# A change to a kernel

A Trainium2 kernel in raw Bass for eight cores. Each change is traced through the code before it is run; then its result is given, and at the end why.

## The inputs

From the reference program:

~~~python
kernel_name = 'mk_sandwich_d1_jaxref_1024_83c07e'
def setup_inputs(seed: int = 0):
    np.random.seed(seed)
    _w = jnp.asarray
    def _L0_attn_setup():
        import jax, jax.numpy as jnp
        import numpy as np
        D_MODEL = 1024
        NUM_HEADS = 16
        WINDOW = 128
        DISP = WINDOW // 2
        SHIFTED = True
        NEG = -9000000000000000.0
        def _create_mask(w):
            m = np.ones((w, w), dtype=np.float32)
            m[:DISP, -DISP:] = 0.0
            m[-DISP:, :DISP] = 0.0
            return jnp.asarray(m)
        key = jax.random.key(seed)
        ks = jax.random.split(key, 5)
        b, s, d = (4, 8192, D_MODEL)
        sc = 1.0 / np.sqrt(d)
        return {'x': jax.random.normal(ks[0], (b, s, d), jnp.float32), 'w_qkv': jax.random.normal(ks[1], (d, 3 * d), jnp.float32) * sc, 'b_qkv': jax.random.normal(ks[2], (3 * d,), jnp.float32) * 0.02, 'w_o': jax.random.normal(ks[3], (d, d), jnp.float32) * sc, 'b_o': jax.random.normal(ks[4], (d,), jnp.float32) * 0.02}
    _L0_attn_in = _L0_attn_setup()
    def _L0_ffn_setup():
        import jax, jax.numpy as jnp
        import numpy as np
        B, S, D = (2, 2048, 1024)
        I = 512
        E = 16
        TOP_K = 2
        def _mlp(x, wg, wu, wd):
            return jnp.einsum('bsi,id->bsd', jax.nn.silu(x @ wg) * (x @ wu), wd)
        key = jax.random.key(seed)
        ks = jax.random.split(key, 10)
        sc_d = 1.0 / np.sqrt(D)
        sc_i = 1.0 / np.sqrt(I)
        return {'x': jax.random.normal(ks[0], (B, S, D), dtype=jnp.float32), 'gate_w': jax.random.normal(ks[1], (D, E), dtype=jnp.float32) * sc_d, 'gate_b': jnp.zeros((E,), dtype=jnp.float32), 'shared_wg': jax.random.normal(ks[2], (D, I), dtype=jnp.float32) * sc_d, 'shared_wu': jax.random.normal(ks[3], (D, I), dtype=jnp.float32) * sc_d, 'shared_wd': jax.random.normal(ks[4], (I, D), dtype=jnp.float32) * sc_i, 'experts_wg': jax.random.normal(ks[5], (E, D, I), dtype=jnp.float32) * sc_d, 'experts_wu': jax.random.normal(ks[6], (E, D, I), dtype=jnp.float32) * sc_d, 'experts_wd': jax.random.normal(ks[7], (E, I, D), dtype=jnp.float32) * sc_i}
    _L0_ffn_in = _L0_ffn_setup()
    _d = {
        "L0_attn_x": _L0_attn_in["x"],
        "L0_attn_w_qkv": _L0_attn_in["w_qkv"],
        "L0_attn_b_qkv": _L0_attn_in["b_qkv"],
        "L0_attn_w_o": _L0_attn_in["w_o"],
        "L0_attn_b_o": _L0_attn_in["b_o"],
        "L0_ffn_gate_w": _L0_ffn_in["gate_w"],
        "L0_ffn_gate_b": _L0_ffn_in["gate_b"],
        "L0_ffn_shared_wg": _L0_ffn_in["shared_wg"],
        "L0_ffn_shared_wu": _L0_ffn_in["shared_wu"],
        "L0_ffn_shared_wd": _L0_ffn_in["shared_wd"],
        "L0_ffn_experts_wg": _L0_ffn_in["experts_wg"],
        "L0_ffn_experts_wu": _L0_ffn_in["experts_wu"],
        "L0_ffn_experts_wd": _L0_ffn_in["experts_wd"],
    }
    _x0 = _d["L0_attn_x"]
    _d["L0_attn_x"] = jax.random.normal(jax.random.fold_in(jax.random.key(seed), 1), (8, 4096, 1024), dtype=_x0.dtype)
    del _x0
    return _d
~~~

## The kernel

This version passes the check below. Parts that the changes do not touch are left out, as marked.

~~~python
from contextlib import ExitStack
import numpy as np
import concourse.bass as bass
import concourse.mybir as mybir
F32 = mybir.dt.float32
HALF = mybir.dt.float16
I32 = mybir.dt.int32
U8 = mybir.dt.uint8
NPHALF = np.float16
AF = mybir.ActivationFunctionType
ALU = mybir.AluOpType
AX = mybir.AxisListType
D = 1024
NE = 16
DI = 512
NQ = 2
ST = 128 * NQ
NSEG = 2 * NQ
NSLOT = 4
# ... lines 20 to 29 stand in the diff
NOB = 3
def build(ntok):
    nc = bass.Bass("TRN2", target_bir_lowering=False)
    NT = ntok // 128
# ... lines 34 to 39 stand in the diff
    wo = nc.dram_tensor("wo", [D, D], F32, kind="ExternalInput")
    gatew = nc.dram_tensor("gatew", [D, NE], F32, kind="ExternalInput")
    swg = nc.dram_tensor("swg", [D, DI], F32, kind="ExternalInput")
    swu = nc.dram_tensor("swu", [D, DI], F32, kind="ExternalInput")
    swd = nc.dram_tensor("swd", [DI, D], F32, kind="ExternalInput")
    ewg = nc.dram_tensor("ewg", [NE, D, DI], F32, kind="ExternalInput")
    ewu = nc.dram_tensor("ewu", [NE, D, DI], F32, kind="ExternalInput")
    ewd = nc.dram_tensor("ewd", [NE, DI, D], F32, kind="ExternalInput")
    bqk = nc.dram_tensor("bqk", [128, 16], F32, kind="ExternalInput")
# ... lines 49 to 55 stand in the diff
    z2h = nc.dram_tensor("z2h", [ntok, D], HALF)
    yh = nc.dram_tensor("yh", [NTILE * 128, D], F32)
    scr = nc.dram_tensor("scr", [NE + 1, 128, NCH * 512], HALF)
    ctx = ExitStack()
# ... lines 60 to 71 stand in the diff
    oh2 = sb("oh2", [128, NT, NE], HALF)
    gw1 = sb("gw1", [128, NT], F32)
    gw2 = sb("gw2", [128, NT], F32)
# ... lines 75 to 77 left out
    idx = sb("idx", [128, NJ], I32)
    t_slot = sb("t_slot", [128, NJ], I32)
    t_src = sb("t_src", [128, NJ], I32)
    t_flag = sb("t_flag", [128, NJ], I32)
# ... lines 82 to 88 left out
    st4 = sb("st4", [128, 6], F32)
    nm4, rstd4, nmr4 = st4[:, 0:2], st4[:, 2:4], st4[:, 4:6]
    ids = cst[:, 0:128]
# ... lines 92 to 107 stand in the diff
    z1_tm = sb("z1_tm", [128, 2, D], HALF, ctx_a)
    z1_fm = sb("z1_fm", [128, 8, ST], HALF, ctx_a)
    qf = sb("qf", [128, 8, ST], HALF, ctx_a)
    kf = sb("kf", [128, 8, ST], HALF, ctx_a)
    vt = sb("vt", [128, NQ, D], HALF, ctx_a)
    of = sb("of", [128, 8, ST], HALF, ctx_a)
    ctx_f = ExitStack()
    bobf = sb("bobf", [128, D], F32, ctx_f)
    ctx_f.close()
    z2_tm = sb("z2_tm", [128, 2, D], HALF, ctx_a)
    sm = sb("sm", [128, 2, 512], F32, ctx_a)
    psb = sb("psb", [128, 2, 512], HALF, ctx_a)
    pts = sb("pts", [128, 2, 512], HALF, ctx_a)
    bvm = sb("bvm", [128, 8, 128], HALF, ctx_a)
    bobs = sb("bobs", [128, D], HALF, ctx_a)
    esel = sb("esel", [128, 128], HALF, ctx_a)
    gatew_sb = sb("gatew_sb", [128, 8, NE], HALF, ctx_a)
    bqk_sb = sb("bqk_sb", [128, 16], F32, ctx_a)
    bqk8 = sb("bqk8", [128, 8], F32, ctx_a)
    bvc = sb("bvc", [128, 8], F32, ctx_a)
    mx = sb("mx", [128, 2, 8], F32, ctx_a)
    ssum = sb("ssum", [128, 8], F32, ctx_a)
    rr = sb("rr", [128, 8], F32, ctx_a)
    glr = sb("glr", [128, 2, GB * NQ, NE], F32, ctx_a)
    gl = sb("gl", [128, GB * NQ, NE], F32, ctx_a)
    ge = sb("ge", [128, GB * NQ, NE], F32, ctx_a)
    m1 = sb("m1", [128, GB * NQ], F32, ctx_a)
    m2 = sb("m2", [128, GB * NQ], F32, ctx_a)
    mi = sb("mi", [128, GB * NQ], F32, ctx_a)
# ... lines 137 to 153 stand in the diff
    posf = sb("posf", [128, 2, NT], F32, ctx_r)
    til_i = sb("til_i", [128, 2, NT], I32, ctx_r)
    row_i = sb("row_i", [128, 2, NT], I32, ctx_r)
    til_f = sb("til_f", [128, 2, NT], F32, ctx_r)
    row_f = sb("row_f", [128, 2, NT], F32, ctx_r)
    ej = sb("ej", [128, NJ], F32, ctx_r)
# ... lines 160 to 165 stand in the diff
    ob = sb("ob", [128, NOB, D], F32, ctx_y)
    sb("slot_room", [128, NCH * 1024], U8, ctx_y)
    y1b = sb("y1b", [128, NYB, D], F32, ctx_y)
    y2b = sb("y2b", [128, NYB, D], F32, ctx_y)
    ctx_y.close()
    psa = ctx.enter_context(nc.psum_tensor("PSA", [128, 8, 512], F32))
    PS = psa.ap()
    PSH = psa.ap().bitcast(HALF)
# ... lines 174 to 178 left out
    s_conv0 = sem("s_conv0")
    s_conv1 = sem("s_conv1")
    s_x = [sem(f"s_xld{i}") for i in range(NX)]
    s_x2st = [sem(f"s_x2st{i}") for i in range(4)]
    s_z2st = [sem("s_z2st0"), sem("s_z2st1")]
    s_w0 = [sem(f"s_w0_{i}") for i in range(NSLOT)]
    s_wg = [sem(f"s_wg{i}") for i in range(NSLOT)]
    s_wd = [sem(f"s_wd{i}") for i in range(NSLOT)]
    s_zg = [sem(f"s_zg{i}") for i in range(4)]
    s_cvs = sem("s_cvs")
    s_shw = sem("s_shw")
    s_yst = [sem(f"s_yst{i}") for i in range(3)]
    s_y1 = [sem(f"s_y1_{i}") for i in range(NYB)]
    s_y2 = [sem(f"s_y2_{i}") for i in range(NYB)]
    s_x2l = [sem(f"s_x2l{i}") for i in range(NXB)]
# ... lines 194 to 206 left out
    s_ix = sem("s_ix")
# ... lines 208 to 212 left out
    s_su = sem("s_su")
    s_sd = sem("s_sd")
# ... lines 215 to 228 left out
    s_sgs = sem("s_sgs")
# ... lines 230 to 240 left out
    s_oh = sem("s_oh")
    s_tbl = sem("s_tbl")
    s_idx = sem("s_idx")
# ... lines 244 to 247 left out
    s_sh = sem("s_sh")
# ... lines 249 to 261 left out
    def prog_gpsimd(gp):
# ... lines 263 to 289 left out
        for r in range(2):
            gp.wait_ge(s_z2st[r], 16 * (NT // 2))
        gp.wait_ge(s_idx, 1)
        for j in range(NTILE):
            if j >= 4:
                gp.wait_ge(s_zt, j - 3)
            gp.indirect_dma_start(
                out=zt[:, j % 4, :], out_offset=None, in_=z2h[:, :],
                in_offset=bass.IndirectOffsetOnAxis(ap=idx[:, j:j + 1], axis=0)).then_inc(s_zg[j % 4], 16)
# ... lines 299 to 309 left out
        for t in range(NT):
# ... lines 311 to 314 left out
            gp.wait_ge(s_x2l[t % NXB], 16 * n_of(t, NXB))
            gp.tensor_tensor(out=ob[:, t % NOB, :], in0=ob[:, t % NOB, :], in1=x2b[:, t % NXB, :],
                             op=ALU.add).then_inc(s_fin, 1)
    def prog_sync(sp):
# ... lines 319 to 323 left out
        sp.dma_start(out=cst[:, :], in_=consth[:, :]).then_inc(s_cst, 16)
        sp.dma_start(out=bqk_sb[:, :], in_=bqk[:, :]).then_inc(s_cst, 16)
        load_x(2)
        load_x(3)
        sp.dma_start(out=cf[:, :], in_=constf[:, :]).then_inc(s_bias, 16)
        sp.dma_start(out=gbb[:, :], in_=gbrow.ap().broadcast_to([128, NE])).then_inc(s_bias, 16)
        sp.dma_start(out=bvc[:, :], in_=bvcol[:, :]).then_inc(s_bias, 16)
        sp.dma_start(out=bobf[0:1, :], in_=borow[:, :]).then_inc(s_bias, 16)
        sp.dma_start(out=bobf[32:33, :], in_=borow[:, :]).then_inc(s_bias, 16)
        for t in range(4, NX):
            load_x(t)
        for t in range(NT):
# ... lines 336 to 342 stand in the diff
            sp.dma_start(out=x2h[128 * t:128 * (t + 1), :], in_=xr[:, t % NX, :]
                         ).then_inc(s_x2st[t % 4], 16)
            sp.wait_ge(s_z2, t + 1)
            sp.dma_start(out=z2h[128 * t:128 * (t + 1), :], in_=z2_tm[:, t % 2, :]
                         ).then_inc(s_z2st[t % 2], 16)
            if t + NX < NT:
                sp.wait_ge(s_x2st[t % 4], 16 * n_of(t, 4))
                load_x(t + NX)
        sp.wait_ge(s_wo, NT)
        for r in range(4):
# ... lines 353 to 361 stand in the diff
        r_flag = sp.alloc_register("r_flag")
        def reload(j, lo, hi):
            sp.reg_load(r_src, t_src[0:1, j:j + 1])
# ... lines 365 to 367 left out
            v_dst = sp.snap(r_dst, min_val=0, max_val=NSLOT - 1)
            v_flag = sp.snap(r_flag, min_val=0, max_val=1)
            ld = sp.dma_start(
                out=wslot[:, bass.ds(v_dst, 1), 2 * lo:2 * hi].rearrange("p a f -> p (a f)").bitcast(HALF),
                in_=scr[bass.ds(v_src, 1), :, lo:hi].rearrange("a p f -> (a p) f"),
# ... lines 373 to 380 left out
        for j in range(NSTEP + 1):
            if j < NSTEP:
                sp.wait_ge(s_up, j + 1)
                reload(j, 0, 16 * 512).then_inc(s_wg[j % NSLOT], 16)
            if j >= 1:
                sp.wait_ge(s_dn, j)
                reload(j - 1, 16 * 512, NCH * 512).then_inc(s_wd[(j - 1) % NSLOT], 16)
        def load_x2(t):
            sp.dma_start(out=x2b[:, t % NXB, :], in_=x2h[128 * t:128 * (t + 1), :]
                         ).then_inc(s_x2l[t % NXB], 16)
# ... lines 391 to 400 left out
    def prog_tensor(pe):
        def mm8(out, lhs, rhs):
            last = None
            for kc in range(8):
                last = pe.matmul(out, lhs(kc), rhs(kc), start=(kc == 0), stop=(kc == 7))
            return last
        def z1_tr(g, q):
# ... lines 408 to 418 left out
            for c in range(8):
                last = pe.transpose(PSH[:, 4, 128 * c:128 * c + 128],
                                    z1_tm[:, t % 2, 128 * c:128 * c + 128], ids)
            last.then_inc(s_tr1, 1)
        def qk(g, c):
# ... lines 424 to 429 left out
            for which in range(2):
                off = 1024 * which + 128 * c
                last = mm8(PS[:, c % 2, ST * which:ST * which + ST],
                           lambda kc: wqkv_sb[:, kc, off:off + 128], lambda kc: z1_fm[:, kc, :])
            last.then_inc(s_qk, 1)
# ... lines 435 to 443 left out
        def scores(g, p):
# ... lines 445 to 448 left out
            for ci in range(2):
                c = 2 * p + ci
                for s in range(NSEG):
# ... lines 452 to 455 left out
                    last = pe.matmul(PS[64:128, b, o:o + 64],
# ... lines 457 to 459 left out
            last.then_inc(s_s, 1)
        def p_tr(g, p):
# ... lines 462 to 472 left out
            for blk in range(4):
                last = pe.transpose(PSH[:, 4, 128 * blk:128 * blk + 128],
                                    psb[:, p % 2, 128 * blk:128 * blk + 128], ids)
            last.then_inc(s_pt, 1)
        def pv(g, p, parity):
# ... lines 478 to 485 left out
            for ci in range(2):
                c = 2 * p + ci
                for s in range(parity, NSEG, 2):
                    tq = s // 2
                    for hp in range(2):
                        last = pe.matmul(
# ... lines 492 to 497 left out
            last.then_inc(s_pva if parity == 0 else s_pv, 1)
        def out_proj(t, jh):
# ... lines 500 to 510 left out
            for c in range(8):
                last = pe.matmul(PS[:, 6 + jh, :], of[:, c, 128 * q:128 * q + 128],
                                 wo_sb[:, c, 512 * jh:512 * jh + 512], start=False,
                                 stop=(c == 7))
            if jh == 1:
                last.then_inc(s_wo, 1)
        def z2_tr(t):
# ... lines 518 to 521 left out
            elif q == 0:
# ... lines 523 to 526 left out
            for c in range(8):
                last = pe.transpose(PSH[:, 4, 128 * c:128 * c + 128],
                                    z2_tm[:, t % 2, 128 * c:128 * c + 128], ids)
            last.then_inc(s_tr2, 1)
        def gate(g):
            pe.wait_ge(s_yfm, NQ * (g + 1))
            pe.wait_ge(s_x2, NQ * (g + 1))
            if g == 0:
                pe.wait_ge(s_gw, 16)
# ... lines 536 to 542 stand in the diff
        z1_tr(0, 1)
        pe.wait_ge(s_wqkv, 64)
# ... lines 545 to 548 left out
        for i in range(NG + 1):
# ... lines 550 to 619 left out
            if i == 0:
                pe.wait_ge(s_bvm, 1)
                pe.wait_ge(s_wo_ld, 16)
                for jh in range(2):
# ... lines 624 to 657 stand in the diff
            pe.wait_ge(s_zg[j % 4], 16 * n_of(j, 4))
# ... lines 659 to 665 stand in the diff
            last.then_inc(s_zt, 1)
        def weights_of(j):
            pe.reg_load(r_slot, t_slot[0:1, j:j + 1])
            return pe.snap(r_slot, min_val=0, max_val=NSLOT - 1)
        def chunk(v_slot, i):
            ch = wslot[:, bass.ds(v_slot, 1), 1024 * i:1024 * (i + 1)]
# ... lines 672 to 674 left out
        def up_first(j, v_slot):
            pe.wait_ge(s_zfm, j + 1)
            if j < NSLOT:
                for s in range(j + 1):
                    pe.wait_ge(s_w0[s], 16)
            else:
                pe.wait_ge(s_wg[(j - NSLOT) % NSLOT], 16 * n_of(j - NSLOT, NSLOT))
# ... lines 682 to 692 left out
        def up_second(j, v_slot):
            for k in range(4, 8):
                for which in range(2):
                    mm = pe.matmul(PS[:, 2 + 2 * (j % 2) + which, :],
                                   zfm[:, j % 2, 128 * k:128 * k + 128],
                                   chunk(v_slot, 8 * which + k), start=False, stop=(k == 7))
                    pe.free_register(address_of(mm))
            mm.then_inc(s_up, 1)
        def h_tr(j):
# ... lines 702 to 704 left out
            for i in range(4):
                last = pe.transpose(PSH[:, 1, 128 * i:128 * i + 128],
                                    hb[:, j % 2, 128 * i:128 * i + 128], ids)
            last.then_inc(s_ht, 1)
        def down(j, v_slot):
            pe.wait_ge(s_hfm, j + 1)
            if j >= NSLOT:
                pe.wait_ge(s_wd[(j - NSLOT) % NSLOT], 16 * n_of(j - NSLOT, NSLOT))
            if j >= 1:
                pe.wait_ge(s_yd, j)
                pe.wait_ge(s_ya, j)
            else:
                pe.wait_ge(s_idx, 1)
            for half in range(2):
                for i in range(4):
                    mm = pe.matmul(PS[:, 6 + half, :], hfm[:, j % 2, 128 * i:128 * i + 128],
# ... lines 721 to 724 left out
        def forget(v_slot, first):
            n = int(first.name.split("_")[-1])
            pe.free_register(bass.RegisterHandle(f"PE_tmp_{n - 2}", pe.engine))
            pe.free_register(v_slot.val)
# ... lines 729 to 745 left out
        for r in range(NSLOT):
            pe.wait_ge(s_wg[r], 16 * n_of(NSTEP - 1 - (NSTEP - 1 - r) % NSLOT, NSLOT))
            pe.wait_ge(s_wd[r], 16 * n_of(NSTEP - 1 - (NSTEP - 1 - r) % NSLOT, NSLOT))
# ... lines 749 to 765 stand in the diff
            act.wait_ge(s_var[stage], t + 1)
            act.activation(out=rs, in_=mva[:, k, 1:2], func=AF.Ln, bias=epsc[:, 0:1], scale=1.0)
# ... lines 768 to 778 left out
        def ln2(t):
            ps = PS[:, 6:8, :].rearrange("p a b -> p (a b)")
            norm(1, t, rsa[:, 2 + t % 2:3 + t % 2], nma[:, 2 + t % 2:3 + t % 2], ps, ps
                 ).then_inc(s_t2, 1)
        def ln3(t):
            if t >= 2:
                act.wait_ge(s_z2st[t % 2], 16 * (t // 2))
# ... lines 786 to 788 left out
        def copy(out, src):
            return act.activation(out=out, in_=src, func=AF.Identity, bias=0.0, scale=1.0)
        def z1_evac(t):
            act.wait_ge(s_tr1, t + 1)
            if t % 2 == 0 and t >= 2:
                act.wait_ge(s_v, 2 * t)
            copy(z1_fm[:, :, 128 * (t % 2):128 * (t % 2) + 128],
# ... lines 796 to 802 stand in the diff
            if g >= 1:
                act.wait_ge(s_s, 4 * (g - 1) + c // 2 + 1)
            act.activation(out=qf[:, c, :], in_=PS[:, c % 2, 0:ST], func=AF.Identity,
                           bias=bqk8[:, c:c + 1], scale=0.125).then_inc(s_qkev, 1)
            act.activation(out=kf[:, c, :], in_=PS[:, c % 2, ST:2 * ST], func=AF.Identity,
                           bias=bqk_sb[:, 8 + c:9 + c], scale=1.0).then_inc(s_qkev, 1)
        def v_evac(g, vi):
# ... lines 810 to 812 left out
            copy(vt[:, vi // 2, 512 * (vi % 2):512 * (vi % 2) + 512], PS[:, vi % 2, :]
# ... lines 814 to 826 left out
        def logits(g):
# ... lines 828 to 832 left out
            copy(glr[:, n % 2, q0:q0 + NQ, :],
                 PS[:, 6, 0:NQ * NE].rearrange("p (q e) -> p q e", e=NE)).then_inc(s_gl, 1)
# ... lines 835 to 850 left out
        for i in range(NG + 1):
# ... lines 852 to 909 left out
            if nxt:
                v_evac(i + 1, 3)
# ... lines 912 to 924 stand in the diff
                act.wait_ge(s_h, j - 1)
            act.activation(out=gs[:, j % 2, :], in_=PS[:, 2 + 2 * (j % 2), :],
                           func=AF.Silu).then_inc(s_gs, 1)
        silu(0)
        for j in range(NTILE):
# ... lines 930 to 934 left out
            act.activation(out=ysb[:, j % 3, 512:1024], in_=PS[:, 7, :], func=AF.Identity,
# ... lines 936 to 938 left out
            act.dma_start(out=yh[128 * j:128 * (j + 1), :], in_=ysb[:, j % 3, :]
                          ).then_inc(s_yst[j % 3], 16)
        def norm3(t):
            act.wait_ge(s_x2l[t % NXB], 16 * n_of(t, NXB))
# ... lines 943 to 962 left out
        norm3(0)
        for t in range(NT):
# ... lines 965 to 970 stand in the diff
            v.bn_stats(bnst[:, 0, :], src[:, 0:512])
            v.bn_stats(bnst[:, 1, :], src[:, 512:1024])
            v.drain()
            return v.bn_aggr(dst, flat(bnst.ap()))
        def norm_stats(stage, t, src):
# ... lines 976 to 978 left out
            v.tensor_scalar(out=ngm[:, k:k + 1], in0=mva[:, k, 0:1], scalar1=-1.0, scalar2=None,
                            op0=ALU.mult, op1=ALU.bypass).then_inc(s_var[stage], 1)
# ... lines 981 to 988 left out
        def x2_add(t):
            v.wait_ge(s_t2, t + 1)
            x = xr[:, t % NX, :]
            v.tensor_tensor(out=x, in0=PS[:, 6:8, :].rearrange("p a b -> p (a b)"), in1=x,
                            op=ALU.add).then_inc(s_x2, 1)
# ... lines 994 to 1007 left out
        def normalise(g, p):
# ... lines 1009 to 1015 left out
            v.tensor_tensor(out=pr, in0=pr, in1=rr[:, :].unsqueeze(2).broadcast_to([128, 8, 64]),
                            op=ALU.mult).then_inc(s_p, 1)
# ... lines 1018 to 1038 left out
        def gating_bias(n):
            v.wait_ge(s_gl, GB * (n + 1))
            v.drain()
            v.tensor_tensor(out=gl[:, :, :], in0=glr[:, n % 2, :, :],
                            in1=gbb[:, :].unsqueeze(1).broadcast_to([128, nt, NE]),
                            op=ALU.add).then_inc(s_glb, 1)
# ... lines 1045 to 1069 left out
        def gating_count(n):
            for t in range(nt * n, nt * (n + 1)):
                last = v.tensor_tensor(out=cum[:, t + 1, :], in0=cum[:, t, :], in1=cnt[:, t, :],
# ... lines 1073 to 1075 left out
            last.then_inc(s_cnt, 1)
# ... lines 1077 to 1079 left out
        v.tensor_scalar(out=bqk8[:, :], in0=bqk_sb[:, 0:8], scalar1=0.125, scalar2=None,
                        op0=ALU.mult, op1=ALU.bypass).then_inc(s_bq8, 1)
# ... lines 1082 to 1087 left out
        for i in range(NG + 1):
# ... lines 1089 to 1124 left out
            if i == 0:
                v.wait_ge(s_bmm, 1)
                for r in (0, 32):
                    v.tensor_tensor(out=bobf[r:r + 1, :], in0=bobf[r:r + 1, :],
                                    in1=PS[r:r + 1, 6:8, :].rearrange("p a b -> p (a b)"),
                                    op=ALU.add)
# ... lines 1131 to 1138 left out
            if n >= 0:
                if i % GB == 1:
                    gating_bias(n)
                elif i % GB == 2:
                    gating_first(n)
                elif i % GB == 3:
# ... lines 1145 to 1159 stand in the diff
        bt = big[:, 0:NT * NE].rearrange("p (a b) -> p a b", b=NE)
        v.tensor_tensor(out=b32, in0=PS[:, 1, 0:NE].unsqueeze(2).broadcast_to([128, NE, 32]),
                        in1=thr, op=ALU.is_gt)
        v.drain()
        v.tensor_reduce(ntl[:, :], b32, axis=AX.X, op=ALU.add)
        v.drain()
        v.tensor_tensor(out=b16, in0=ntl[:, :].unsqueeze(1).broadcast_to([128, NE, NE]), in1=low,
                        op=ALU.mult)
        v.drain()
        v.tensor_reduce(stt_e[:, :], b16, axis=AX.X, op=ALU.add)
        v.drain()
        v.tensor_tensor(out=end_e[:, :], in0=stt_e[:, :], in1=ntl[:, :], op=ALU.add)
        v.tensor_scalar(out=stt_e[:, :], in0=stt_e[:, :], scalar1=128.0, scalar2=None,
                        op0=ALU.mult, op1=ALU.bypass)
        v.drain()
# ... lines 1175 to 1180 stand in the diff
            v.tensor_reduce(posf[:, k, :], bt, axis=AX.X, op=ALU.add)
            v.drain()
        v.tensor_copy(posi[:, :, :], posf[:, :, :])
        v.drain()
        v.tensor_scalar(out=til_i[:, :, :], in0=posi[:, :, :], scalar1=7, scalar2=None,
                        op0=ALU.arith_shift_right, op1=ALU.bypass)
        v.tensor_scalar(out=row_i[:, :, :], in0=posi[:, :, :], scalar1=127, scalar2=None,
                        op0=ALU.bitwise_and, op1=ALU.bypass)
# ... lines 1189 to 1194 stand in the diff
        v.drain()
        v.tensor_reduce(ej[:, :], bj, axis=AX.X, op=ALU.add)
        v.drain()
        v.tensor_scalar(out=ej[:, :], in0=ej[:, :], scalar1=float(NE - 1), scalar2=None,
                        op0=ALU.min, op1=ALU.bypass)
        v.drain()
        v.tensor_scalar(out=ej_i[:, :], in0=ej[:, :], scalar1=1.0, scalar2=None,
                        op0=ALU.add, op1=ALU.bypass)
        v.tensor_tensor(out=chg[:, 0:NJ - 1], in0=ej[:, 1:NJ], in1=ej[:, 0:NJ - 1],
                        op=ALU.not_equal)
        v.drain()
        v.tensor_scalar(out=ixf[:, :], in0=ej[:, :], scalar1=float(NE - NSLOT) + 0.5,
                        scalar2=None, op0=ALU.is_lt, op1=ALU.bypass)
        v.tensor_scalar(out=t_slot[:, :], in0=ej_i[:, :], scalar1=NSLOT - 1, scalar2=None,
                        op0=ALU.bitwise_and, op1=ALU.bypass)
        v.tensor_scalar(out=t_src[:, :], in0=ej[:, :], scalar1=float(NSLOT),
                        scalar2=float(NE), op0=ALU.add, op1=ALU.min)
# ... lines 1212 to 1247 stand in the diff
                v.wait_ge(s_up, j - 1)
            v.tensor_copy(zfm[:, j % 2, :], PSH[:, 0, 0:D]).then_inc(s_zfm, 1)
        def gate_up(j):
# ... lines 1251 to 1253 left out
            v.tensor_tensor(out=hb[:, j % 2, :], in0=gs[:, j % 2, :],
                            in1=PS[:, 3 + 2 * (j % 2), :], op=ALU.mult).then_inc(s_h, 1)
        def h_evac(j):
# ... lines 1257 to 1259 left out
            v.tensor_copy(hfm[:, j % 2, :], PSH[:, 1, 0:DI]).then_inc(s_hfm, 1)
        def y_evac(j):
# ... lines 1262 to 1264 left out
            v.tensor_copy(ysb[:, j % 3, 0:512], PS[:, 6, :]).then_inc(s_yd, 1)
# ... lines 1266 to 1275 left out
        for t in range(NT):
# ... lines 1277 to 1279 left out
            v.scalar_tensor_tensor(out=a, in0=y1b[:, t % NYB, :], scalar=gw1[:, t:t + 1], in1=a,
                                   op0=ALU.mult, op1=ALU.add)
            v.drain()
            v.wait_ge(s_y2[t % NYB], 16 * n_of(t, NYB))
            v.scalar_tensor_tensor(out=a, in0=y2b[:, t % NYB, :], scalar=gw2[:, t:t + 1], in1=a,
                                   op0=ALU.mult, op1=ALU.add)
            v.drain()
            v.wait_ge(s_sd, t + 1)
            b = 4 + 2 * (t % 2)
            v.tensor_tensor(out=a, in0=flat(PS[:, b:b + 2, :]), in1=a, op=ALU.add).then_inc(s_fa, 1)
            if t >= 2:
                v.wait_ge(s_o, t - 1)
            stats(mv[:, t % 2, :], a)
# ... lines 1293 to 1298 stand in the diff
        block.tensor(prog_tensor)
        block.scalar(prog_scalar)
        block.vector(prog_vector)
    ctx.close()
    return nc
from concourse.bass_utils import run_bass_kernel_spmd
def _permute_wqkv(w_qkv):
    w = np.asarray(w_qkv, np.float32)
    idx = np.zeros(3 * D, np.int64)
    for c in range(8):
        for j in range(128):
            h = 2 * c + (1 if j >= 64 else 0)
            m = j % 64
            idx[128 * c + j] = h * 192 + m
            idx[1024 + 128 * c + j] = h * 192 + 64 + m
    for h in range(16):
        for m in range(64):
            idx[2048 + 64 * h + m] = h * 192 + 128 + m
    return np.ascontiguousarray(w[:, idx])
def _host_layout(b_qkv, b_o, gate_b):
    bqk = np.zeros((128, 16), np.float32)
    b_qkv = np.asarray(b_qkv, np.float32)
    for c in range(8):
        for p in range(128):
            h = 2 * c + (1 if p >= 64 else 0)
            m = p % 64
# ... lines 1325 to 1342 stand in the diff
        gbrow=np.asarray(gate_b, np.float32).reshape(1, NE),
        consth=consth.astype(NPHALF),
        constf=constf,
    )
def kernel(L0_attn_x, L0_attn_w_qkv, L0_attn_b_qkv, L0_attn_w_o, L0_attn_b_o,
           L0_ffn_gate_w, L0_ffn_gate_b, L0_ffn_shared_wg, L0_ffn_shared_wu,
           L0_ffn_shared_wd, L0_ffn_experts_wg, L0_ffn_experts_wu, L0_ffn_experts_wd):
    x = np.ascontiguousarray(np.asarray(L0_attn_x, np.float32))
# ... lines 1351 to 1353 left out
    shared = dict(
        wqkv=_permute_wqkv(L0_attn_w_qkv),
        wo=np.ascontiguousarray(np.asarray(L0_attn_w_o, np.float32)),
        gatew=np.ascontiguousarray(np.asarray(L0_ffn_gate_w, np.float32)),
# ... lines 1358 to 1368 left out
~~~

## The check

Each version is built for the chip and then run in the instruction-level simulator with its race detector on. The run must end, and the outputs must be finite and agree with the reference within bounds. A version can fail by a data race, a semaphore race, a deadlock, NaN or inf, wrong values, a read of memory that it has not written, or a refusal by the build. The simulator fills memory that was never written with NaN and refuses most reads of bytes that still belong to an earlier tile. The race detector takes semaphore waits and drains, with what follows from them, as order. Queue order serves between TensorE's matmuls and transposes, except in the row-tile case below; on another engine it does not order a compute instruction's write after an earlier compute instruction's read, whatever the distance. It also counts as data races, when nothing orders them, two engines on one PSUM bank and 32-partition quadrant, reads included; two matmuls from different row tiles of one tiling mode into one bank and quadrant; and two Pool instructions in which different Q7 cores both read or both write the same 16 partitions, the cores being counted from each operand's start partition. A wait on an engine's compute instruction covers its earlier compute instructions. Most reads of SBUF or PSUM bytes last written under another tensor's name are refused, padding included.

## Change 1, to the kernel above

~~~diff
--- before.py
+++ after.py
@@ -20,10 +20,11 @@
 NCH = 24
 NX = 7
 GB = 4
-C_REV, C_THR, C_LOW, C_J, C_P = 0, 16, 48, 304, 384
-NCF = 385
+C_REV, C_THR, C_LOW = 0, 16, 48
+NCF = 304
 NJ = 80
-NOH = 6
+NOH = 3
+OB = 4
 SH_SLOT = (NE + 1) % NSLOT
 NYB = 5
 NXB = 6
@@ -34,6 +35,7 @@
     NG = NT // NQ
     NTILE = 2 * NT + NE - 1
     NSTEP = NTILE - NSLOT + 1
+    NSB = 16
     NSH = NT
     xh = nc.dram_tensor("x", [ntok, D], F32, kind="ExternalInput")
     wqkv = nc.dram_tensor("wqkv", [D, 3 * D], F32, kind="ExternalInput")
@@ -49,7 +51,7 @@
     bvcol = nc.dram_tensor("bvcol", [128, 8], F32, kind="ExternalInput")
     borow = nc.dram_tensor("borow", [1, D], F32, kind="ExternalInput")
     gbrow = nc.dram_tensor("gbrow", [1, NE], F32, kind="ExternalInput")
-    consth = nc.dram_tensor("consth", [128, 512], HALF, kind="ExternalInput")
+    consth = nc.dram_tensor("consth", [128, 512 + ntok // 128], HALF, kind="ExternalInput")
     constf = nc.dram_tensor("constf", [128, NCF], F32, kind="ExternalInput")
     outh = nc.dram_tensor("out", [ntok, D], F32, kind="ExternalOutput")
     x2h = nc.dram_tensor("x2h", [ntok, D], F32)
@@ -60,12 +62,11 @@
     ctx_a = ExitStack()
     ctx_b = ExitStack()
     ctx_r = ExitStack()
-    ctx_z = ExitStack()
     def sb(name, shape, dt, stack=ctx):
         return stack.enter_context(nc.sbuf_tensor(name, shape, dt))
     def sem(name):
         return ctx.enter_context(nc.semaphore(name))
-    cst = sb("cst", [128, 512], HALF)
+    cst = sb("cst", [128, 512 + ntok // 128], HALF)
     cf = sb("cf", [128, NCF], F32)
     gbb = sb("gbb", [128, NE], F32)
     oh1 = sb("oh1", [128, NT, NE], HALF)
@@ -92,16 +93,7 @@
     ustr = cst[:, 128:256]
     ones = cst[:, 256:384]
     iota = cst[:, 384:512]
-    z2_fm = sb("z2_fm", [128, 8, ntok], HALF, ctx_z)
-    ctx_z.close()
-    zfm = sb("zfm", [128, 2, D], HALF, ctx_z)
-    gs = sb("gs", [128, 2, DI], F32, ctx_z)
-    hb = sb("hb", [128, 2, DI], HALF, ctx_z)
-    hfm = sb("hfm", [128, 2, DI], HALF, ctx_z)
-    ysb = sb("ysb", [128, 3, D], F32, ctx_z)
-    x2b = sb("x2b", [128, NXB, D], F32, ctx_z)
-    ctx_z.close()
-    sb("z2_room", [128, 8, ntok], HALF)
+    val = cst[:, 512:512 + NT]
     wqkv_sb = sb("wqkv_sb", [128, 8, 3 * D], HALF, ctx_a)
     wo_sb = sb("wo_sb", [128, 8, D], HALF, ctx_a)
     xr = sb("xr", [128, NX, D], F32, ctx_a)
@@ -137,17 +129,21 @@
     den = sb("den", [128, GB * NQ], F32, ctx_a)
     cnt = sb("cnt", [128, NT, NE], HALF, ctx_a)
     cum = sb("cum", [128, NT + 1, NE], HALF, ctx_a)
+    z2_fm = sb("z2_fm", [128, NT // 4, 8, 512], HALF, ctx_a)
     ctx_a.close()
     wslot = sb("wslot", [128, NSLOT, NCH * 1024], U8, ctx_b)
-    hss = sb("hss", [128, NT // 4, 4, 512], HALF, ctx_b)
+    hss = sb("hss", [128, 4, 4, 512], HALF, ctx_b)
     zt = sb("zt", [128, 4, D], HALF, ctx_b)
+    x2b = sb("x2b", [128, NXB, D], F32, ctx_b)
+    zfm = sb("zfm", [128, 2, D], HALF, ctx_b)
+    gs = sb("gs", [128, 2, DI], F32, ctx_b)
+    hb = sb("hb", [128, 2, DI], HALF, ctx_b)
+    hfm = sb("hfm", [128, 2, DI], HALF, ctx_b)
+    ysb = sb("ysb", [128, 3, D], F32, ctx_b)
     ctx_b.close()
     sb("route_room", [128, NSLOT, NCH * 1024], U8, ctx_r)
-    sb("route_room2", [128, 12288], U8, ctx_r)
-    big = sb("big", [128, NJ * NE], F32, ctx_r)
+    sb("route_room2", [128, 24576], U8, ctx_r)
     pos = sb("pos", [128, NT, NE], F32, ctx_r)
-    sb("route_room3", [128, 12288 - 4 * (NJ * NE + NT * NE)], U8, ctx_r)
-    ohr = sb("ohr", [128, NOH, 128 + 2 * NJ], HALF, ctx_r)
     ntl = sb("ntl", [128, NE], F32, ctx_r)
     stt_e = sb("stt_e", [128, NE], F32, ctx_r)
     end_e = sb("end_e", [128, NE], F32, ctx_r)
@@ -160,6 +156,12 @@
     ej_i = sb("ej_i", [128, NJ], I32, ctx_r)
     chg = sb("chg", [128, NJ], F32, ctx_r)
     ixf = sb("ixf", [128, NJ], F32, ctx_r)
+    ctx_o = ExitStack()
+    big = sb("big", [128, NJ * NE], F32, ctx_o)
+    ctx_o.close()
+    oh_row = sb("oh_row", [128, NOH, OB, 128], HALF, ctx_r)
+    oh_val = sb("oh_val", [128, NOH, OB, NJ], HALF, ctx_r)
+    oh_til = sb("oh_til", [128, NOH, OB, NJ], HALF, ctx_r)
     ctx_r.close()
     ctx_y = ExitStack()
     acc = sb("acc", [128, NOB, D], F32, ctx_y)
@@ -336,7 +338,8 @@
             if t == NT - NQ:
                 sp.wait_ge(s_cvs, 48)
                 sp.wait_ge(s_v, 4 * NG)
-                sp.dma_start(out=wslot[:, 0, :].bitcast(HALF), in_=scr[NE]).then_inc(s_shw, 16)
+                sp.dma_start(out=wslot[:, 0, 0:16384].bitcast(HALF), in_=scr[NE][:, 0:8192]
+                             ).then_inc(s_shw, 16)
                 sp.wait_ge(s_conv0, 16 * 3 * (NSLOT - 1))
                 sp.dma_start(out=wslot[:, 1, :].bitcast(HALF), in_=scr[0]).then_inc(s_w0[0], 16)
             sp.wait_ge(s_x2, t + 1)
@@ -353,9 +356,12 @@
             sp.wait_ge(s_x2st[r], 16 * (NT // 4))
         sp.dma_start(out=wslot[:, 2, :].bitcast(HALF), in_=scr[1]).then_inc(s_w0[1], 16)
         sp.dma_start(out=wslot[:, 3, :].bitcast(HALF), in_=scr[2]).then_inc(s_w0[2], 16)
-        sp.wait_ge(s_su, NSH)
         sp.wait_ge(s_conv1, 16 * 3 * (NE - NSLOT + 1))
-        sp.dma_start(out=wslot[:, 0, :].bitcast(HALF), in_=scr[3]).then_inc(s_w0[3], 16)
+        sp.dma_start(out=wslot[:, 0, 16384:24576].bitcast(HALF), in_=scr[3][:, 8192:12288]
+                     ).then_inc(s_w0[3], 16)
+        sp.wait_ge(s_su, NSB)
+        sp.dma_start(out=wslot[:, 0, 0:16384].bitcast(HALF), in_=scr[3][:, 0:8192]
+                     ).then_inc(s_w0[3], 16)
         sp.wait_ge(s_tbl, 1)
         r_src = sp.alloc_register("r_src")
         r_dst = sp.alloc_register("r_dst")
@@ -536,7 +542,7 @@
             for q in range(NQ):
                 t = NQ * g + q
                 last = mm8(PS[:, 6, NE * q:NE * q + NE],
-                           lambda kc: z2_fm[:, kc, 128 * t:128 * t + 128],
+                           lambda kc: z2_fm[:, t // 4, kc, 128 * (t % 4):128 * (t % 4) + 128],
                            lambda kc: gatew_sb[:, kc, :])
             last.then_inc(s_gate, 1)
         z1_tr(0, 0)
@@ -624,34 +630,43 @@
                     last = mm8(PS[:, 6 + jh, :], lambda c: bvm[:, c, :],
                                lambda c: wo_sb[:, c, 512 * jh:512 * jh + 512])
                 last.then_inc(s_bmm, 1)
-        def shared_up(gi):
+        def shared_up(gi, slot, bank):
             sg, i = gi // 4, gi % 4
             if gi >= 2:
                 pe.wait_ge(s_sh, gi - 1)
             for which in range(2):
                 base = 8192 * which + 256 * i
-                last = mm8(PS[:, 2 + 2 * (gi % 2) + which, :],
-                           lambda k: wslot[:, 0, base + 1024 * k:base + 1024 * k + 256].bitcast(HALF),
-                           lambda k: z2_fm[:, k, 512 * sg:512 * sg + 512])
+                last = mm8(PS[:, bank + which, :],
+                           lambda k: wslot[:, slot, base + 1024 * k:base + 1024 * k + 256].bitcast(HALF),
+                           lambda k: z2_fm[:, sg, k, :])
             last.then_inc(s_su, 1)
         pe.wait_ge(s_shw, 16)
         pe.wait_ge(s_yfm, NT)
         pe.wait_ge(s_sub, 4 * NG)
         pe.wait_ge(s_of, 4 * NG)
-        shared_up(0)
+        shared_up(0, 0, 2)
+        shared_up(1, 0, 4)
         pe.wait_ge(s_cnt, NG // GB)
         pe.wait_ge(s_vev, 4 * NG)
         pe.matmul(PS[:, 0, :], ustr, flat(cnt[:, :, :]), start=True, stop=False)
         pe.matmul(PS[:, 0, :], ones, flat(cum[:, 0:NT, :]), start=False, stop=True)
         pe.matmul(PS[:, 1, 0:NE], ones, cum[:, NT, :], start=True, stop=True).then_inc(s_rank, 1)
-        shared_up(1)
-        for gi in range(2, NSH):
-            for i in range(3 * (gi - 2), min(3 * (gi - 1), 2 * NT)):
-                pe.wait_ge(s_oh, i + 1)
-                pe.matmul(PS[:, 6, 0:2 * NJ], ohr[:, i % NOH, 0:128],
-                          ohr[:, i % NOH, 128:128 + 2 * NJ],
-                          start=(i == 0), stop=(i == 2 * NT - 1)).then_inc(s_ix, 1)
-            shared_up(gi)
+        def token_of_row(n):
+            pe.wait_ge(s_oh, n + 1)
+            for q in range(OB):
+                t = (OB * n + q) % NT
+                lhs = oh_row[:, n % NOH, q, :]
+                last = pe.matmul(PS[:, 6, 0:NJ], lhs, oh_val[:, n % NOH, q, :],
+                                 start=(OB * n + q == 0), stop=(OB * n + q == 2 * NT - 1))
+                if t >= 16:
+                    last = pe.matmul(PS[:, 7, 0:NJ], lhs, oh_til[:, n % NOH, q, :],
+                                     start=(OB * n + q == 16), stop=(OB * n + q == 2 * NT - 1))
+            last.then_inc(s_ix, 1)
+        for gi in range(2, NSB):
+            shared_up(gi, 0, 2 + 2 * (gi % 2))
+            if 4 <= gi < 12:
+                token_of_row(2 * (gi - 4))
+                token_of_row(2 * (gi - 4) + 1)
         r_slot = pe.alloc_register("r_slot")
         pe.wait_ge(s_tbl, 1)
         def z_tr(j):
@@ -659,7 +674,7 @@
             if j >= 1:
                 pe.wait_ge(s_zfm, j)
             else:
-                pe.wait_ge(s_sh, NSH)
+                pe.wait_ge(s_sh, NSB)
             for c in range(8):
                 last = pe.transpose(PSH[:, 0, 128 * c:128 * c + 128],
                                     zt[:, j % 4, 128 * c:128 * c + 128], ids)
@@ -749,17 +764,24 @@
         pe.wait_ge(s_h, NTILE)
         pe.wait_ge(s_yd, NTILE)
         pe.wait_ge(s_ya, NTILE)
-        for t in range(NT):
+        def shared_down(t):
             if t >= 2:
                 pe.wait_ge(s_fa, t - 1)
+            pe.wait_ge(s_sh, 4 * (t // 4 + 1))
             for half in range(2):
                 for i in range(4):
                     ch = 1024 * (16 + 2 * i + half)
                     last = pe.matmul(PS[:, 4 + 2 * (t % 2) + half, :],
-                                     hss[:, t // 4, i, 128 * (t % 4):128 * (t % 4) + 128],
+                                     hss[:, t // 4 % 4, i, 128 * (t % 4):128 * (t % 4) + 128],
                                      wslot[:, SH_SLOT, ch:ch + 1024].bitcast(HALF),
                                      start=(i == 0), stop=(i == 3))
             last.then_inc(s_sd, 1)
+        for t in range(0, NT, 2):
+            shared_down(t)
+            shared_down(t + 1)
+            if 4 <= t < 20:
+                shared_up(NSB + t - 4, SH_SLOT, 0)
+                shared_up(NSB + t - 3, SH_SLOT, 2)
     def prog_scalar(act):
         def norm(stage, t, rs, nm, src, dst):
             k = 2 * stage + t % 2
@@ -796,7 +818,7 @@
                  PSH[:, 4, :].rearrange("p (a c) -> p a c", c=128)).then_inc(s_z1fm, 1)
         def z2_evac(t):
             act.wait_ge(s_tr2, t + 1)
-            copy(z2_fm[:, :, 128 * t:128 * t + 128],
+            copy(z2_fm[:, t // 4, :, 128 * (t % 4):128 * (t % 4) + 128],
                  PSH[:, 4, :].rearrange("p (a c) -> p a c", c=128)).then_inc(s_yfm, 1)
         def qk_evac(g, c):
             act.wait_ge(s_qk, 8 * g + c + 1)
@@ -912,13 +934,14 @@
             if i > GB and i % GB == 1:
                 gate_exp(i // GB - 1)
         gate_exp(NG // GB - 1)
-        for gi in range(NSH):
+        def shared_silu(gi, bank):
             act.wait_ge(s_su, gi + 1)
-            if gi == 20:
-                for r in range(2):
-                    act.wait_ge(s_z2st[r], 16 * (NT // 2))
-            act.activation(out=hss[:, gi // 4, gi % 4, :], in_=PS[:, 2 + 2 * (gi % 2), :],
+            if gi >= NSB:
+                act.wait_ge(s_sd, 4 * ((gi - NSB) // 4 + 1))
+            act.activation(out=hss[:, gi // 4 % 4, gi % 4, :], in_=PS[:, bank, :],
                            func=AF.Silu).then_inc(s_sgs, 1)
+        for gi in range(NSB):
+            shared_silu(gi, 2 + 2 * (gi % 2))
         def silu(j):
             act.wait_ge(s_up, j + 1)
             if j >= 2:
@@ -965,6 +988,9 @@
             if t + 1 < NT:
                 norm3(t + 1)
             norm4(t)
+            if t % 2 == 0 and 4 <= t < 20:
+                shared_silu(NSB + t - 4, 0)
+                shared_silu(NSB + t - 3, 2)
     def prog_vector(v):
         def stats(dst, src):
             v.drain()
@@ -1145,15 +1171,21 @@
                     gating_second(n)
                 else:
                     gating_count(n)
+        def shared_gate_up(gi, bank):
+            h = hss[:, gi // 4 % 4, gi % 4, :]
+            v.wait_ge(s_sgs, gi + 1)
+            v.tensor_tensor(out=h, in0=h, in1=PS[:, bank, :], op=ALU.mult).then_inc(s_sh, 1)
         n = NG // GB - 1
         gating_bias(n)
         gating_first(n)
+        shared_gate_up(0, 3)
         gating_second(n)
         gating_count(n)
+        shared_gate_up(1, 5)
         v.wait_ge(s_rank, 1)
         thr = cf[:, C_THR:C_THR + 32].unsqueeze(1).broadcast_to([128, NE, 32])
         low = cf[:, C_LOW:C_LOW + NE * NE].rearrange("p (a b) -> p a b", b=NE)
-        jj = cf[:, C_J:C_J + NJ].unsqueeze(2).broadcast_to([128, NJ, NE])
+        jj = iota[:, 0:NJ].unsqueeze(2).broadcast_to([128, NJ, NE])
         b32 = big[:, 0:NE * 32].rearrange("p (a b) -> p a b", b=32)
         b16 = big[:, 0:NE * NE].rearrange("p (a b) -> p a b", b=NE)
         bj = big[:, :].rearrange("p (a b) -> p a b", b=NE)
@@ -1175,6 +1207,7 @@
         v.tensor_tensor(out=pos[:, :, :], in0=PS[:, 0, :].rearrange("p (t e) -> p t e", e=NE),
                         in1=stt_e[:, :].unsqueeze(1).broadcast_to([128, NT, NE]), op=ALU.add)
         v.drain()
+        shared_gate_up(2, 3)
         for k, oh in enumerate((oh1, oh2)):
             v.tensor_tensor(out=bt, in0=oh[:, :, :], in1=pos[:, :, :], op=ALU.mult)
             v.drain()
@@ -1189,6 +1222,34 @@
         v.drain()
         v.tensor_copy(til_f[:, :, :], til_i[:, :, :])
         v.tensor_copy(row_f[:, :, :], row_i[:, :, :])
+        v.drain()
+        shared_gate_up(3, 5)
+        def one_hot(n):
+            k, t, r = OB * n // NT, OB * n % NT, n % NOH
+            if n >= NOH:
+                v.wait_ge(s_ix, n - NOH + 1)
+            v.tensor_tensor(out=oh_til[:, r, :, :],
+                            in0=iota[:, 0:NJ].unsqueeze(1).broadcast_to([128, OB, NJ]),
+                            in1=til_f[:, k, t:t + OB].unsqueeze(2).broadcast_to([128, OB, NJ]),
+                            op=ALU.is_equal)
+            v.tensor_tensor(out=oh_row[:, r, :, :],
+                            in0=iota.unsqueeze(1).broadcast_to([128, OB, 128]),
+                            in1=row_f[:, k, t:t + OB].unsqueeze(2).broadcast_to([128, OB, 128]),
+                            op=ALU.is_equal)
+            v.drain()
+            v.tensor_tensor(out=oh_val[:, r, :, :], in0=oh_til[:, r, :, :],
+                            in1=val[:, t:t + OB].unsqueeze(2).broadcast_to([128, OB, NJ]),
+                            op=ALU.mult).then_inc(s_oh, 1)
+        for gi in range(4, 12):
+            one_hot(2 * (gi - 4))
+            one_hot(2 * (gi - 4) + 1)
+            shared_gate_up(gi, 3 + 2 * (gi % 2))
+        v.wait_ge(s_ix, 2 * NT // OB)
+        v.tensor_scalar(out=ixf[:, :], in0=PS[:, 7, 0:NJ], scalar1=2048.0, scalar2=None,
+                        op0=ALU.mult, op1=ALU.bypass)
+        v.drain()
+        v.tensor_tensor(out=idx[:, :], in0=PS[:, 6, 0:NJ], in1=ixf[:, :],
+                        op=ALU.add).then_inc(s_idx, 1)
         v.drain()
         v.tensor_tensor(out=bj, in0=jj, in1=end_e[:, :].unsqueeze(1).broadcast_to([128, NJ, NE]),
                         op=ALU.is_ge)
@@ -1212,36 +1273,8 @@
         v.drain()
         v.tensor_tensor(out=t_flag[:, 0:NJ - 1], in0=chg[:, 0:NJ - 1], in1=ixf[:, 0:NJ - 1],
                         op=ALU.mult).then_inc(s_tbl, 1)
-        def one_hot(i):
-            k, t, r = i // NT, i % NT, i % NOH
-            if i >= NOH:
-                v.wait_ge(s_ix, i - NOH + 1)
-            v.tensor_scalar(out=ohr[:, r, 0:128], in0=iota, scalar1=row_f[:, k, t:t + 1],
-                            scalar2=None, op0=ALU.is_equal, op1=ALU.bypass)
-            v.tensor_scalar(out=ohr[:, r, 128:128 + NJ], in0=iota[:, 0:NJ],
-                            scalar1=til_f[:, k, t:t + 1], scalar2=cf[:, C_P:C_P + 1],
-                            op0=ALU.is_equal, op1=ALU.mult)
-            v.tensor_scalar(out=ohr[:, r, 128 + NJ:128 + 2 * NJ], in0=iota[:, 0:NJ],
-                            scalar1=til_f[:, k, t:t + 1], scalar2=float(t),
-                            op0=ALU.is_equal, op1=ALU.mult)
-            v.drain().then_inc(s_oh, 1)
-        def shared_gate_up(gi):
-            h = hss[:, gi // 4, gi % 4, :]
-            v.wait_ge(s_sgs, gi + 1)
-            v.tensor_tensor(out=h, in0=h, in1=PS[:, 3 + 2 * (gi % 2), :],
-                            op=ALU.mult).then_inc(s_sh, 1)
-        for gi in range(NSH):
-            if 3 * gi < 2 * NT:
-                for i in range(3 * gi, min(3 * gi + 3, 2 * NT)):
-                    one_hot(i)
-            elif 3 * gi < 2 * NT + 3:
-                v.wait_ge(s_ix, 2 * NT)
-                v.tensor_scalar(out=ixf[:, :], in0=PS[:, 6, NJ:2 * NJ], scalar1=128.0,
-                                scalar2=None, op0=ALU.mult, op1=ALU.bypass)
-                v.drain()
-                v.tensor_tensor(out=idx[:, :], in0=PS[:, 6, 0:NJ], in1=ixf[:, :],
-                                op=ALU.add).then_inc(s_idx, 1)
-            shared_gate_up(gi)
+        for gi in range(12, NSB):
+            shared_gate_up(gi, 3 + 2 * (gi % 2))
         def z_evac(j):
             v.wait_ge(s_zt, j + 1)
             if j >= 2:
@@ -1293,6 +1326,9 @@
             v.drain()
             v.tensor_scalar(out=nm4[:, t % 2:t % 2 + 1], in0=mv[:, t % 2, 0:1], scalar1=-1.0,
                             scalar2=None, op0=ALU.mult, op1=ALU.bypass).then_inc(s_var[3], 1)
+            if t % 2 == 1 and 5 <= t < 21:
+                shared_gate_up(NSB + t - 5, 1)
+                shared_gate_up(NSB + t - 4, 3)
     with nc.Block() as block:
         block.sync(prog_sync)
         block.gpsimd(prog_gpsimd)
@@ -1325,18 +1361,17 @@
             bqk[p, c] = b_qkv[h * 192 + m]
             bqk[p, 8 + c] = b_qkv[h * 192 + 64 + m]
     bv = np.concatenate([b_qkv[h * 192 + 128:h * 192 + 192] for h in range(16)])
-    consth = np.zeros((128, 512), np.float32)
+    consth = np.zeros((128, 544), np.float32)
     consth[:, 0:128] = np.eye(128)
     consth[:, 128:256] = np.triu(np.ones((128, 128)), 1)
     consth[:, 256:384] = 1.0
     consth[:, 384:512] = np.arange(128)[None, :]
+    consth[:, 512:544] = 128 * (np.arange(32) % 16)[None, :] + np.arange(128)[:, None]
     constf = np.zeros((128, NCF), np.float32)
     constf[:, C_REV:C_REV + NE] = NE - np.arange(NE)
     constf[:, C_THR:C_THR + 32] = 128.0 * np.arange(32)
     constf[:, C_THR] = -1.0
     constf[:, C_LOW:C_LOW + NE * NE] = np.tril(np.ones((NE, NE)), -1).reshape(1, -1)
-    constf[:, C_J:C_J + NJ] = np.arange(NJ)
-    constf[:, C_P] = np.arange(128)
     return dict(
         bqk=bqk, bvcol=np.ascontiguousarray(bv.reshape(8, 128).T),
         borow=np.asarray(b_o, np.float32).reshape(1, D),
~~~

### Trace

1. The hunks in order, with ntok 4096, NT 32, NG 16, NTILE 79, NSTEP 76.
 - Constants: NCF 304, NOH 3, OB 4, NSB 16; `cst` gains 32 columns (`val`).
 - `z2_room` and the ctx_z group go; `z2_fm` becomes [128,8,8,512] at the end of ctx_a. `hss` shrinks to 4 groups; `x2b` to `ysb` move into ctx_b.
 - Route buffers: `route_room2` is 24576 bytes, `big` shares bytes with `oh_row/oh_val/oh_til`.
 - SP: the slot 0 loads are split; both parts of scr[3] increment `s_w0[3]`.
 - PE: `shared_up` takes a slot and a bank, 16 units early and 16 late; `token_of_row` uses banks 6 and 7; `shared_down` is interleaved.
 - ACT and Vector: `shared_silu`, `shared_gate_up`, `one_hot`, `idx`, and the late units.
 - Host: `consth` is 544 wide.

2. Space. ctx_a is the largest group. Old peak: ctx_a without `z2_fm`, plus `z2_room` of 65536 bytes, plus `cst` 1024 and `cf` 1540. New peak: the same 65536 inside ctx_a, `cst` 1088, `cf` 1216. In tensor sizes the change is 64 - 324 = -260 bytes. It fits.

3. Does late `z2_fm` survive the tile phase? Summing the printed ctx_a tensors puts `z2_fm` at about 140192 from the base. Group sg starts at 140192+8192*sg, so group 4 starts at 172960, and ctx_b ends at 172032. Groups 4 to 7 are untouched; groups 0 to 3 are overwritten by the `x2b` tail, `zfm`, `gs`, `hb`, `hfm` and `ysb`. Their readers, the `gate` matmuls and units 0 to 15, stand before `z_tr` on PE; `s_zt`, `s_up` and `s_dn` cover them, and SP waits `s_su` at NSB.

4. The removed wait in silu at gi == 20 on `s_z2st`: old `hss` ran to 131072 and covered `z2_tm` (118784 to 122880). New `hss` is 98304 to 114688, over `z1_fm`, `qf`, `kf` and `vt`. PE reads those before any `s_su` increment, which `act.wait_ge(s_su, gi + 1)` covers. `zt` lies over `of` and `z2_tm`, and gpsimd waits `s_z2st` and `s_idx`. The removal is harmless.

5. `big` against the one-hot ring: 5120 bytes against 3072+1920+1920. `big` is last reduced before a drain, and `one_hot(0)` comes after further drains. `bj` is written again only after `v.wait_ge(s_ix, 2 * NT // OB)`, that is 16, so all 16 `token_of_row` calls have read. `bj` is written before its reduce reads it, so the name is right.

6. Ring by hand. n=0,1,2 take slots 0,1,2 with no wait. n=3 waits `s_ix` 1, given by `token_of_row(0)` after unit 4 on PE, which needs only `s_sh` 3. n=15 waits 13, and `token_of_row(12)` follows unit 10. No cycle appears. Bank 6 starts at index 0; bank 7 starts at index 16 (n=4, q=0); both stop at 63. `val` reaches 2047, exact in fp16; bank 7 times 2048 adds the upper half. The indices are right.

7. Early banks. Unit 0 uses 2,3 and unit 1 uses 4,5 before the rank matmuls in 0,1. `s_yfm`, `s_sub` and `s_of` are waited first. Does Vector stall by calling `shared_gate_up(0, 3)` before `gating_second`? ACT runs `gate_exp` and then unit 0; the former needs gating steps already issued. No printed wait closes a cycle. Unit 2 waits `s_sh` 1 before reusing bank 2, so bank reuse is ordered.

8. Slot 0 reload. SP first issues `scr[3][:, 8192:12288]` into bytes 16384:24576 with `.then_inc(s_w0[3], 16)`. It then waits `s_su` for NSB and issues `scr[3][:, 0:8192]` into bytes 0:16384, again with `.then_inc(s_w0[3], 16)`. The full value is now 32. Does the consumer ask for 32?

9. The consumer is unchanged: in `up_first`, `for s in range(j + 1): pe.wait_ge(s_w0[s], 16)`. At j=0,1,2 this tests `s_w0[0..2]`, one DMA each, full at 16. At j=3 it tests `s_w0[3]` >= 16 while two DMAs add 32. Could SP have waited for the first before issuing the second? Between them stands only `sp.wait_ge(s_su, NSB)`, a PE semaphore that says nothing of the first load. The two are unordered, and their engine increments can mix; the Trainium skill's DMA page warns that with two DMAs in flight on one semaphore a partial count can be filled by the other's completions.

10. Does another line cover the second DMA? For j >= 4 PE waits `s_wg[...]`, whose increments come from later reloads; `up_first` at tile 3 has no such wait. The omitted lines 682 to 692 are unchanged from a version in which `s_w0[3]` reached only 16, so a passing wait of 32 there was impossible. Expert 3 uses slot (3+1)%4 = 0, so the wait for 16 at tile 3 does not order its gate and up reads behind the bytes 0:16384 load. This is a real fault on every schedule, though the bytes may have landed by then.

11. Late phase. SH_SLOT is 17 % 4 = 1; expert 12 reloads source 16 there, gate part included, and `s_wg`/`s_wd` are waited for all r. `slot_room` keeps those bytes. Unit 16 uses banks 0,1 and unit 17 banks 2,3; unit 18 waits `s_sh` 17 and unit 19 waits 18. ACT waits `s_sd` 4 for units 16 to 19, so `hss` group 0 is free. `shared_down(16)` needs `s_sh` 20, given by Vector at t=5 and t=7; the last, t=31, needs 32, given at t=19. No deadlock is seen.

12. Route bytes and `x2b`: route buffers occupy about 122880 to 134592, inside `x2b`. SP waits `s_tbl` before its later loads, and Vector's table work ends there. The exact `load_x2` calls are left out, but they sit after that wait.

13. Weighing. Layout, ring, banks and the late half close. The certain fault is `s_w0[3]`: two unordered 16-increments against a wait for 16, met by PE at tile 3. The slot 0 weight read that the wait for 16 leaves uncovered follows from the same omission but comes at or after that wait. A semaphore race is therefore the expected first report, with a data race on `wslot` as the next candidate.

Verdict before the run: it fails with a semaphore race (chance of passing: 4 in 100).

### Result

The version failed with a semaphore race.

~~~text
SemaphoreRace: PE (I-13005) waits for semaphore $123 s_w0_3 >= 16, which can be met by SP (I-251) (incremented it to 16) and also by SP (I-253) (incremented it to 32): on hardware the wait may pass after either.
~~~

## Trying a fix

Steps 8 and 9 found it: I-251 and I-253 are the two `scr[3]` loads, taking `s_w0_3` to 16 and 32, while PE's I-13005 waits for 16. The repair must make PE wait for both loads; the printed loads on `s_w0[0]` to `s_w0[2]` and `s_shw` stay single.

~~~diff
--- before.py
+++ after.py
@@ -692,5 +692,5 @@
             if j < NSLOT:
                 for s in range(j + 1):
-                    pe.wait_ge(s_w0[s], 16)
+                    pe.wait_ge(s_w0[s], 32 if s == 3 else 16)
             else:
                 pe.wait_ge(s_wg[(j - NSLOT) % NSLOT], 16 * n_of(j - NSLOT, NSLOT))
~~~

At tile 3 PE asks for 32, the total of both loads, so neither alone can meet the wait and all of slot 0 has landed. SP's second load needs only `s_su` 16, already given before any tile, so no cycle forms. No space or increment changes. The left-out lines could hold another wait on `s_w0[3]`, and the race may have hidden a fault in the late half, though its banks and `hss` groups recount cleanly. Chance of passing: 87 in 100.

The patched version passed the check.

The patched version passed, which confirms the total of 32; it was not run on a chip. The patch cures the fault. At tile 3 the gate and up reads now also wait for bytes 16384:24576, which `down` alone reads. The forecast's "needs only `s_su` 16" is false: `sp.wait_ge(s_conv1, 16 * 3 * (NE - NSLOT + 1))` also stands before that load. No printed place needs the same mend.

## Why change 1 failed

The case turns on the rule that for DMA increments a wait for at least a count, not already known to be met, is safe only if every further increment comes after the wait or after the increments that it counted. The Trainium skill's page on DMA adds that with two DMAs in flight on one semaphore a partial count can be filled by the other's completions. On a chip, the wait could therefore pass with bytes 0:16384 not landed. The second `scr[3]` load is ordered after neither PE's wait nor the first load's increments. Before the change one DMA loaded `scr[3]` into slot 0 and gave `s_w0[3]` its only 16.

The trace in hindsight. The verdict was right, and steps 8 and 9 decided it. Recounted: slot (3+1)%4 = 0, `z2_fm` base 140192, ctx_b end 172032 and the change of -260 bytes in tensor sizes all hold.

Step 12's range holds too. The two rooms are 98304+24576 = 122880 bytes, and the printed tensors after them, `pos` to `oh_til`, add 11712 with `big` sharing the ring's bytes, so they end at 134592. `x2b` runs from 122880 to 147456, so the overlap stays inside it; the patched version keeps that layout.

Step 10's inference about left-out lines was sound: the earlier version passed with a single increment of 16 on `s_w0[3]`, so a wait for 32 there would never have been met. Step 13's second candidate, the `wslot` race, is removed by the same wait for both loads. Steps 7, 11 and 12 leaned partly on left-out lines; the patched version clears them in the simulator.

To carry over. When one load is split into two DMAs, check every wait on its semaphore: it is enough that each part has its own semaphore and wait, or that the reader waits for the total of both parts. A reader of the first part alone may also wait for that part's count on a shared semaphore, if the second part's increments are ordered after that wait or after the first part's increments.
